# A change to a kernel

A Trainium2 kernel in raw Bass. Each change is traced through the code before it is run; then its result is given, and at the end why.

## The inputs

The reference program's inputs, by name, type and shape:

~~~text
x: float32 [4, 2048, 512]
ctx_1024: float32 [4, 77, 512]
g_xattn: float32 [1]
g_ffn: float32 [1]
L0_ffn_W: float32 [512, 512]
L0_ffn_b: float32 [512]
L0_ffn_lora_down: float32 [4, 100]
L0_ffn_lora_up: float32 [50, 4]
L0_ffn_down_aux: float32 [100, 512]
L0_ffn_up_aux: float32 [512, 50]
~~~

## The kernel

This version passes the check below. Lines that stand in the diff are not repeated here, as marked.

~~~python
from contextlib import ExitStack
import concourse.bass as bass
from concourse import mybir
F32 = mybir.dt.float32
F32R = mybir.dt.float32r
ALU = mybir.AluOpType
ACT = mybir.ActivationFunctionType
AX = mybir.AxisListType
P = 128
EPS = 1e-5
# ... lines 11 to 17 stand in the diff
    U = low_out.shape[0]
    LQ = 32
    KC = D // P
    TB = S // P
    T = B * TB
    HB = XRING
# ... lines 24 to 32 stand in the diff
        def sb(name, shape, dt=F32):
            return stack.enter_context(nc.sbuf_tensor(name, shape, dt))
        def ps(name, shape, dt=F32):
            return stack.enter_context(nc.psum_tensor(name, shape, dt))
        def sem(name):
            return stack.enter_context(nc.semaphore(name))
# ... lines 39 to 46 stand in the diff
        up_st = sb("up_st", [LR, D], F32R)
        dn_st = sb("dn_st", [LR, D], F32R)
        dn_bn = sb("dn_bn", [LR, 6])
        dn_mv = sb("dn_mv", [LR, 2])
        w_rows = sb("w_rows", [P, KC, D])
        w_cent = sb("w_cent", [P, KC, D])
        w_bn = sb("w_bn", [P, 2, 6])
        w_mv = sb("w_mv", [P, 2, 2])
        w_nmean = sb("w_nmean", [P, 2])
        wc = sb("wc", [P, KC, 2, D + VP], F32R)
        c_rows = sb("c_rows", [V, D])
        c_bn = sb("c_bn", [V, 6])
        c_mv = sb("c_mv", [V, 2])
        c_cent = sb("c_cent", [V, D])
# ... lines 61 to 103 stand in the diff
        ld_b, ld_gates, ld_in, ld_out, ld_ctx = (sem(n) for n in ("ld_b", "ld_gates", "ld_in", "ld_out", "ld_ctx"))
        zeroed, ident_ok, tg_ok, biasg_ok = (sem(n) for n in ("zeroed", "ident_ok", "tg_ok", "biasg_ok"))
        low_mm, dn_own, dn_ok, up_hi_ok, up_ok = (sem(n) for n in ("low_mm", "dn_own", "dn_ok", "up_hi_ok", "up_ok"))
        w_centred = [sem(f"w_centred{i}") for i in range(2)]
        w_own, w_nmean_ok, w_tr, w_hi_ok, w_lo_ok = (sem(n) for n in ("w_own", "w_nmean_ok", "w_tr", "w_hi_ok", "w_lo_ok"))
# ... lines 109 to 198 stand in the diff
                sp.dma_start(out_units[T // UNIT - 1][:, n, :], o_sb[:, t % ORING, :]).then_inc(st_o[-1], 16)
            for i, s in enumerate(st_o):
                sp.wait_ge(s, 16 * (T // ORING) + (16 * (UNIT - 1) if i == len(st_o) - 1 else 0))
        @block.gpsimd
        def _(pool):
            pool.memset(ident[:, :], 0.0).then_inc(ident_ok, 1)
            pool.memset(half_neg[:, :], -0.5).then_inc(ident_ok, 1)
            pool.memset(eps[:, :], EPS).then_inc(ident_ok, 1)
# ... lines 207 to 214 stand in the diff
                    if first(t - 1, 1):
                        pool.wait_ge(biasg_ok, 1)
                    pool.wait_ge(x1_ready, t)
# ... lines 218 to 243 stand in the diff
            act.dma_start(c_rows[:, :], ctx_in[0]).then_inc(ld_ctx, 16)
            act.dma_start(b_row[:, D:D + 2], b_gates[D:D + 2].partition_broadcast(P)).then_inc(ld_gates, 16)
# ... lines 246 to 256 stand in the diff
                act.activation(v_hi[:, D:2 * D], cw_ps(n), ACT.Copy, scale=tg[0:V, 0:1]).then_inc(v_hi_ok, 1)
            def prep(n, k):
                if k == TURN:
# ... lines 260 to 314 stand in the diff
            for i in range(2):
                act.activation(w_cent[:, 2 + i, :], w_rows[:, 2 + i, :], ACT.Copy, scale=-1.0 / D,
                               accum_out=w_nmean[:, i:i + 1]).then_inc(w_nmean_ok, 1)
            act.wait_ge(low_mm, 2)
            act.activation(up_st[:, :], c_ps[0:LR, :], ACT.Copy).then_inc(up_hi_ok, 1)
            for i in range(2):
# ... lines 321 to 327 stand in the diff
                act.activation(wc[:, c, 0, 0:D], w_bank(c), ACT.Copy, scale=tg[:, 1:2]).then_inc(w_hi_ok, 1)
                if c == 0:
                    prep(0, TURN)
            ctx_rows_hi(0)
            ctx_columns(0)
# ... lines 333 to 339 stand in the diff
            pe.matmul(a_ps[0:LR, :], low_in_sb[:, 0:LR], low_in_sb[:, LR:LR + D], start=True, stop=True)\
                .then_inc(low_mm, 1)
            pe.wait_ge(ld_out, 16)
            pe.matmul(c_ps[0:LR, :], low_out_sb[:, 0:LR], low_out_sb[:, LR:LR + D], start=True, stop=True)\
                .then_inc(low_mm, 1)
# ... lines 345 to 351 stand in the diff
                    for c in range(KC):
                        mm = pe.transpose(ct_ps[:, c, :], c_cent[:, c * P:(c + 1) * P], ident[0:V, 0:V])
# ... lines 354 to 431 stand in the diff
                    o = 2 * half + i
                    for c in range(KC):
                        pe.matmul(w_bank(c)[:, o * P:(o + 1) * P], w_cent[:, o, c * P:(c + 1) * P], ident[:, :],
# ... lines 435 to 441 stand in the diff
            for c in range(KC):
                pe.matmul(w_bank(c), dn_st[:, c * P:(c + 1) * P], up_st[:, :], start=False, stop=True,
# ... lines 444 to 453 stand in the diff
                dve.scalar_tensor_tensor(out=v_lo[:, 0:D], in0=c_rows[:, :], scalar=tg[0:V, 0:1],
                                         in1=v_hi[:, 0:D].bitcast(F32), op0=ALU.mult, op1=ALU.subtract)\
                    .then_inc(v_lo_ok, 1)
            def ctx_mean(n):
                dve.bn_aggr(c_mv[:, :], c_bn[:, :]).then_inc(c_own, 1)
            def prep(n, k):
                if k == STATS:
                    dve.wait_ge(ld_ctx, 16 * n + 16)
                    dve.bn_stats(c_bn[:, :], c_rows[:, :]).then_inc(c_own, 1)
                if k == ROWS:
                    ctx_rows_lo(n)
                    ctx_mean(n)
                if k == CENTRE:
                    dve.wait_ge(c_own, 2 * n + 2)
                    dve.tensor_scalar(c_cent[:, :], c_rows[:, :], c_mv[:, 0:1], None, ALU.subtract)\
                        .then_inc(c_centred, 1)
                if k == TURN:
                    dve.wait_ge(ct_hi_ok, n + 1)
                    dve.tensor_tensor(ct[:, 1, :, :], ct_ps, ct[:, 0, :, :].bitcast(F32), ALU.subtract)\
                        .then_inc(ct_lo_ok, 1)
                if k == TAKE:
                    dve.wait_ge(v_hi_ok, 2 * n + 2)
# ... lines 476 to 491 stand in the diff
                if not first(t, 2):
                    dve.wait_ge(var1_ready, t - 1)
                    dve.wait_ge(x1b_ready, t - 1)
# ... lines 495 to 559 stand in the diff
            for c in range(2):
                dve.wait_ge(w_own, c + 1)
                dve.bn_aggr(w_mv[:, c, :], w_bn[:, c, :]).then_inc(w_own, 1)
            for c in range(2):
                dve.wait_ge(w_own, 2 + c + 1)
                dve.tensor_scalar(w_cent[:, c, :], w_rows[:, c, :], w_mv[:, c, 0:1], None, ALU.subtract)\
                    .then_inc(w_centred[0], 1)
            dve.wait_ge(low_mm, 1)
            dve.bn_stats(dn_bn[:, :], a_ps[0:LR, :]).then_inc(dn_own, 1)
            dve.wait_ge(dn_own, 1)
            dve.bn_aggr(dn_mv[:, :], dn_bn[:, :]).then_inc(dn_own, 1)
            dve.wait_ge(dn_own, 2)
            dve.tensor_scalar(dn_st[:, :], a_ps[0:LR, :], dn_mv[:, 0:1], None, ALU.subtract).then_inc(dn_own, 1)
            dve.wait_ge(dn_own, 3)
            dve.scalar_tensor_tensor(out=dn_st[2 * LQ:LR, :], in0=a_ps[2 * LQ:LR, :], scalar=dn_mv[2 * LQ:LR, 0:1],
                                     in1=dn_st[2 * LQ:LR, :].bitcast(F32), op0=ALU.subtract, op1=ALU.subtract)\
                .then_inc(dn_ok, 1)
            dve.wait_ge(up_hi_ok, 1)
            dve.tensor_tensor(up_st[LQ:2 * LQ, :], c_ps[LQ:2 * LQ, :], up_st[LQ:2 * LQ, :].bitcast(F32),
                              ALU.subtract).then_inc(up_ok, 1)
            prep(0, STATS)
# ... lines 581 to 587 stand in the diff
                dve.scalar_tensor_tensor(out=wc[:, c, 1, 0:D], in0=w_bank(c), scalar=tg[:, 1:2],
                                         in1=wc[:, c, 0, 0:D].bitcast(F32), op0=ALU.mult, op1=ALU.subtract)\
                    .then_inc(w_lo_ok, 1)
                if c == 0:
# ... lines 592 to 605 stand in the diff
    import concourse.bacc as bacc
    from concourse.bass_utils import run_bass_kernel_spmd
    nc = bacc.Bacc("TRN2", target_bir_lowering=False, num_devices=1)
    def thrice(a):
        wide = np.zeros((a.shape[0], 64 + a.shape[1]), a.dtype)
# ... lines 611 to 618 stand in the diff
    }
    arrays, args = {}, []
    for name, a in ins.items():
        arrays[f"in_{name}"] = np.ascontiguousarray(a)
        args.append(nc.dram_tensor(f"in_{name}", arrays[f"in_{name}"].shape, mybir.dt.from_np(arrays[f"in_{name}"].dtype),
                                   kind="ExternalInput").ap())
    out = nc.dram_tensor("out", x.shape, F32, kind="ExternalOutput").ap()
    build_kernel(nc, *args, out)
    r = run_bass_kernel_spmd(nc, [arrays], core_ids=[0])
    return r.results[0]["out"]
~~~

## The check

Each version is built for the chip and then run in the instruction-level simulator with its race detector on. The run must end, and the outputs must be finite and agree with the reference within bounds. A version can fail by a data race, a semaphore race, a deadlock, NaN or inf, wrong values, a read of memory that it has not written, or a refusal by the build. The simulator fills memory that was never written with NaN and refuses most reads of bytes that still belong to an earlier tile.

## Change 1, to the kernel above

~~~diff
--- before.py
+++ after.py
@@ -11,7 +11,8 @@
 XRING = 8
 UNIT = 2
 ORING = 4
-def build_kernel(nc, x, ctx_in, W, b_gates, low_in, low_out, out):
+TRING = 4
+def build_kernel(nc, x, xt_in, ctx_in, W, b_gates, low_in, low_out, out):
     B, S, D = x.shape
     V = ctx_in.shape[1]
     LR = low_in.shape[1] - D
@@ -24,9 +25,11 @@
     STATS, ROWS, CENTRE, TURN, PRODUCT, TAKE, SWITCH = HB, HB + 1, HB + 2, HB + 3, HB + 4, HB + 5, 2 * HB - 1
     H = D // 2
     VP = V + 1
-    CUT = V - 32
-    K2 = V + CUT
-    assert TB == 2 * HB and 2 * K2 >= 3 * V and K2 <= P and D == 512
+    Q = P // 2
+    R = V - Q
+    K0 = 96 + R
+    DMAS = 5
+    assert TB == 2 * HB and V + R <= 96 and D == 512
     x_units = x.rearrange("b (u p n) d -> (b u) p n d", p=P, n=UNIT)
     out_units = out.rearrange("b (u p n) d -> (b u) p n d", p=P, n=UNIT)
     with ExitStack() as stack:
@@ -39,8 +42,8 @@
         ident = sb("ident", [P, P])
         b_row = sb("b_row", [P, D + 2])
         tg = sb("tg", [P, 2])
-        half_neg = sb("half_neg", [P, 1])
-        eps = sb("eps", [P, 1])
+        half_neg = sb("half_neg", [P, 2])
+        eps = sb("eps", [P, 2])
         bias_g = sb("bias_g", [P, D])
         low_in_sb = sb("low_in_sb", [low_in.shape[0], LR + D])
         low_out_sb = sb("low_out_sb", [U, LR + D])
@@ -61,43 +64,47 @@
         ct = sb("ct", [P, 2, KC, V], F32R)
         v_hi = sb("v_hi", [V, 2 * D], F32R)
         v_lo = sb("v_lo", [V, 2 * D], F32R)
-        stacks = sb("stacks", [K2, 2, 2, 2 * D], F32R)
+        stacks = sb("stacks", [P, 2, 2, 2 * D], F32R)
         x_sb = sb("x_sb", [P, XRING, D])
-        xT = sb("xT", [P, 2, 2, KC, P], F32R)
+        xt_raw = sb("xt_raw", [P, XRING // UNIT, UNIT, KC, P])
+        xT = sb("xT", [P, TRING, 2, KC, P], F32R)
         bn = sb("bn", [P, 2, 6])
-        mv = sb("mv", [P, 4, 2])
-        var_eps = sb("var_eps", [P, 4])
-        rstd = sb("rstd", [P, 4])
+        stat = sb("stat", [P, 4, 3])
+        stat_eps = sb("stat_eps", [P, 4, 2])
+        rs = sb("rs", [P, 4, 2])
         s_max = sb("s_max", [P, 2])
         neg_max = sb("neg_max", [P, 2])
-        expd = sb("expd", [P, 2, V])
+        expd = sb("expd", [P, 2, Q + V])
         e_sum = sb("e_sum", [P, 2])
         e_inv = sb("e_inv", [P, 2])
-        p_ext = sb("p_ext", [P, 4 * V])
-        pT = sb("pT", [K2, 2, P], F32R)
+        p_ext = sb("p_ext", [P, 2, 2 * V])
+        pT = sb("pT", [P, 2, 2, P], F32R)
         x1 = sb("x1", [P, 2, D])
         x1_sum = sb("x1_sum", [P, 2])
         x1_nmean = sb("x1_nmean", [P, 2])
         squares = sb("squares", [P, D])
-        x1_var = sb("x1_var", [P, 4])
-        var1_eps = sb("var1_eps", [P, 4])
-        rstd1 = sb("rstd1", [P, 4])
-        y_sb = sb("y_sb", [P, 4, D])
         x1_bias = sb("x1_bias", [P, 4, D])
         o_sb = sb("o_sb", [P, ORING, D])
-        y_ps = ps("y_ps", [P, 2, 2, D])
+        y_ps = ps("y_ps", [P, 6, D])
         a_ps = ps("a_ps", [P, D])
-        xt_ps = ps("xt_ps", [P, 2, KC, P])
         c_ps = ps("c_ps", [P, D])
         ct_ps = c_ps[:, 0:KC * V].rearrange("p (c v) -> p c v", c=KC)
-        def scores(j):
-            return y_ps[:, j, 1, H:H + V]
-        def p_transposed(j):
-            return y_ps[0:K2, j, 0, H:D].rearrange("p (s r) -> p s r", s=2)
+        def y_half(k, h):
+            return y_ps[:, (k % 2, 2 + k % 4)[h], :]
+        def y_both(k):
+            lo, hi = k % 2, 2 + k % 4
+            return y_ps[:, lo:hi + 1:hi - lo, 0:H]
+        def scores(k):
+            return y_half(k, 1)[:, H:H + V]
+        def p_transposed(k):
+            return y_half(k, 0)[:, H:H + P]
+        def twice(k):
+            e = expd[:, k % 2, 0:1]
+            return bass.AP(tensor=e.tensor, offset=e.offset, ap=[e.ap[0], [Q, 2], [1, V]])
         def cw_ps(n):
-            return a_ps[0:V, :] if isinstance(n, int) else c_ps[0:V, :]
+            return a_ps[0:V, :] if n == 0 else c_ps[0:V, :]
         def w_bank(c):
-            return y_ps[:, c // 2, c % 2, :]
+            return y_ps[:, 2 + c, :]
         ld_x = [sem(f"ld_x{i}") for i in range(XRING // UNIT)]
         st_o = [sem(f"st_o{i}") for i in range(ORING // UNIT)]
         ld_w = [sem(f"ld_w{i}") for i in range(2)]
@@ -109,90 +116,89 @@
         c_own, c_centred, c_tr, ct_hi_ok, ct_lo_ok = (sem(n) for n in ("c_own", "c_centred", "c_tr", "ct_hi_ok", "ct_lo_ok"))
         c_cols, cw_mm, v_hi_ok, v_lo_ok = (sem(n) for n in ("c_cols", "cw_mm", "v_hi_ok", "v_lo_ok"))
         stacked = [sem(f"stacked{i}") for i in range(2)]
-        xt_ready, xh_ready, xl_ready, x_done = (sem(n) for n in ("xt_ready", "xh_ready", "xl_ready", "x_done"))
-        bn_ok, mv_ready, rs_own, rstd_ready = (sem(n) for n in ("bn_ok", "mv_ready", "rs_own", "rstd_ready"))
-        max_own, nmax_ready, exp_done, inv_own, hi_own, p_ready = (
-            sem(n) for n in ("max_own", "nmax_ready", "exp_done", "inv_own", "hi_own", "p_ready"))
-        s_ready, pt_ready, pT_ready, a_ready, y_ready, y_right_ok, y_left_ok = (
-            sem(n) for n in ("s_ready", "pt_ready", "pT_ready", "a_ready", "y_ready", "y_right_ok", "y_left_ok"))
+        ld_xt = [sem(f"ld_xt{i}") for i in range(XRING // UNIT)]
+        xh_ready, xl_ready, x_done = (sem(n) for n in ("xh_ready", "xl_ready", "x_done"))
+        bn_ok, mv_ready, rs_own, rs_ready = (sem(n) for n in ("bn_ok", "mv_ready", "rs_own", "rs_ready"))
+        max_own, nmax_ready, exp_done, inv_ready, p_ready = (
+            sem(n) for n in ("max_own", "nmax_ready", "exp_done", "inv_ready", "p_ready"))
+        expd_ok = sem("expd_ok")
+        s_ready, pt_ready, pT_hi, pT_lo, a_ready, y_ready = (
+            sem(n) for n in ("s_ready", "pt_ready", "pT_hi", "pT_lo", "a_ready", "y_ready"))
         last_x1b_ready = sem("last_x1b_ready")
-        x1_ready, nmean_ready, var1_ready, x1b_ready, rs1_own, rstd1_ready, out_ready = (
-            sem(n) for n in ("x1_ready", "nmean_ready", "var1_ready", "x1b_ready", "rs1_own", "rstd1_ready", "out_ready"))
-        def all_tiles(eng, step, prep):
-            for k in range(0, HB):
-                step(k, k)
-            with eng.Fori(0, B - 1) as n:
-                for k in range(HB, 2 * HB):
-                    step(n * TB + k, k)
-                    prep(n + 1, k)
-                for k in range(2 * HB, 3 * HB):
-                    step(n * TB + k, k)
-            for k in range(HB, 2 * HB + 1):
-                step((B - 1) * TB + k, k)
+        x1_ready, nmean_ready, var1_ready, x1b_ready, out_ready = (
+            sem(n) for n in ("x1_ready", "nmean_ready", "var1_ready", "x1b_ready", "out_ready"))
+        def all_tiles(step, prep):
+            for t in range(T + 1):
+                step(t, t)
+                if t % TB >= HB and t < T - TB:
+                    prep(t // TB + 1, t % TB)
+        def switches(t, k):
+            return t % TB == k and t < T - TB
         def real(t):
-            return not isinstance(t, int) or 0 <= t < T
-        def tail(t):
-            return isinstance(t, int) and t == T - 1
+            return 0 <= t < T
         def first(t, n):
-            return isinstance(t, int) and t < n
+            return t < n
         def x_landed(eng, t, k):
             eng.wait_ge(ld_x[k % XRING // UNIT], 16 * (unit_turn(t, k, XRING) + 1))
+        def xt_landed(eng, t, k):
+            eng.wait_ge(ld_xt[k % XRING // UNIT], 16 * (unit_turn(t, k, XRING) + 1))
         def unit_turn(t, k, ring):
-            return t // ring if isinstance(t, int) else (t - k % ring) // ring
+            return t // ring
         block = stack.enter_context(nc.Block())
         def load_w(eng, half):
             eng.dma_start(w_rows[:, 2 * half:2 * half + 2, :],
                           W.rearrange("(c p) d -> p c d", p=P)[:, 2 * half:2 * half + 2, :]).then_inc(ld_w[half], 16)
         @block.sync
         def _(sp):
-            def ready(v):
-                return v if isinstance(v, int) else sp.snap(v)
             def load_x(u, slot):
                 sp.dma_start(x_sb[:, UNIT * slot:UNIT * slot + UNIT, :],
-                             x_units[bass.ds(u, 1)].rearrange("o p n d -> p (o n) d")).then_inc(ld_x[slot], 16)
+                             x_units[u:u + 1].rearrange("o p n d -> p (o n) d")).then_inc(ld_x[slot], 16)
+            def load_xt(u, slot):
+                sp.dma_start(xt_raw[:, slot:slot + 1, :, :, :].rearrange("p o n c r -> p (o n c r)"),
+                             xt_in[u:u + 1].rearrange("o p e -> p (o e)")).then_inc(ld_xt[slot], 16)
             def load_ctx(n):
-                sp.dma_start(c_rows[:, :], ctx_in[bass.ds(n, 1)].rearrange("o v d -> (o v) d")).then_inc(ld_ctx, 16)
+                sp.dma_start(c_rows[:, :], ctx_in[n:n + 1].rearrange("o v d -> (o v) d")).then_inc(ld_ctx, 16)
             def stack_rows(n, part):
-                if isinstance(n, int):
+                if n == 0:
                     sp.wait_ge(zeroed, 1)
                 else:
                     sp.wait_ge(y_ready, TB * n - (HB if part == 0 else 0))
                 sp.wait_ge(v_hi_ok, 2 * n + 2)
                 hi, lo, to = v_hi[:, :].bitcast(F32), v_lo[:, :].bitcast(F32), stacks[:, part, :, :].bitcast(F32)
-                for rows, source in ((to[V:K2, 0, :], hi[0:CUT, :]), (to[0:V - CUT, 1, :], hi[CUT:V, :]),
-                                     (to[V - CUT:2 * V - CUT, 1, :], hi)):
+                for rows, source in ((to[0:V, 0, :], hi), (to[96:K0, 0, :], hi[Q:V, :]), (to[0:Q, 1, :], hi[0:Q, :])):
                     sp.dma_start(rows, source).then_inc(stacked[part], 16)
                 sp.wait_ge(v_lo_ok, 2 * n + 2)
-                sp.dma_start(to[0:V, 0, :], lo).then_inc(stacked[part], 16)
-            def unit(u, k, load):
-                o, i = k % (ORING // UNIT), k % (XRING // UNIT)
-                u = ready(u)
-                u_load = ready(u + XRING // UNIT) if load else None
+                for rows, source in ((to[V:V + R, 0, :], lo[Q:V, :]), (to[Q:P, 1, :], lo[0:Q, :])):
+                    sp.dma_start(rows, source).then_inc(stacked[part], 16)
+            def unit(u):
+                o, i, later = u % (ORING // UNIT), u % (XRING // UNIT), u + XRING // UNIT
                 sp.wait_ge(out_ready, UNIT * u + UNIT)
-                sp.dma_start(out_units[bass.ds(u, 1)].rearrange("o p n d -> p (o n) d"),
-                             o_sb[:, UNIT * o:UNIT * o + UNIT, :]).then_inc(st_o[o], 16)
-                if load:
-                    load_x(u_load, i)
+                sp.dma_start(out_units[u].rearrange("p n d -> p (n d)"),
+                             o_sb[:, UNIT * o:UNIT * o + UNIT, :].rearrange("p n d -> p (n d)")).then_inc(st_o[o], 16)
+                if later < T // UNIT:
+                    load_x(later, i)
+                    sp.wait_ge(xl_ready, UNIT * u + UNIT)
+                    load_xt(later, i)
             sp.dma_start(low_in_sb[:, :], low_in).then_inc(ld_in, 16)
             sp.dma_start(low_out_sb[:, :], low_out).then_inc(ld_out, 16)
             load_w(sp, 1)
+            load_xt(0, 0)
             load_x(0, 0)
             for u in range(1, XRING // UNIT):
+                load_xt(u, u)
                 load_x(u, u)
             for part in range(2):
                 stack_rows(0, part)
             NU = TB // UNIT
-            with sp.Fori(0, B - 1) as n:
-                for k in range(NU):
+            for u in range(B * NU - 1):
+                n, k = u // NU, u % NU
+                if n < B - 1:
                     if k == 1:
-                        n_load = ready(n + 1)
                         sp.wait_ge(v_lo_ok, 2 * n + 2)
-                        load_ctx(n_load)
+                        load_ctx(n + 1)
                     if k >= NU - 2:
                         stack_rows(n + 1, k - (NU - 2))
-                    unit(n * NU + k, k, True)
-            for k in range(NU - 1):
-                unit((B - 1) * NU + k, k, k < NU - XRING // UNIT)
+                unit(u)
             for n in range(UNIT):
                 t = T - UNIT + n
                 sp.wait_ge(out_ready, t + 1)
@@ -207,8 +213,12 @@
             pool.wait_ge(ident_ok, 3)
             pool.affine_select(out=ident[:, :], in_=ident[:, :], compare_op=ALU.not_equal, fill=1.0,
                                base=0, pattern=[[-1, P]], channel_multiplier=1).then_inc(ident_ok, 1)
-            pool.memset(stacks[:, :, 1, :].bitcast(F32), 0.0).then_inc(zeroed, 1)
+            pool.memset(stacks[:, :, 0, :].bitcast(F32), 0.0).then_inc(zeroed, 1)
             pool.memset(wc[:, :, :, D + V:D + VP].bitcast(F32), 0.0).then_inc(zeroed, 1)
+            def x_lo(t, k):
+                pool.wait_ge(xh_ready, t + 1)
+                pool.tensor_tensor(xT[:, k % TRING, 1, :, :], xt_raw[:, k % XRING // UNIT, k % UNIT, :, :],
+                                   xT[:, k % TRING, 0, :, :].bitcast(F32), ALU.subtract).then_inc(xl_ready, 1)
             def step(t, k):
                 if real(t - 1) and real(t):
                     j, q = (k - 1) % 2, (k - 1) % 4
@@ -218,26 +228,24 @@
                     if not first(t, 5):
                         pool.wait_ge(out_ready, t - 4)
                     pool.tensor_tensor(x1_bias[:, q, :], x1[:, j, :], bias_g[:, :], ALU.add).then_inc(x1b_ready, 1)
-                if real(t - 1):
-                    q = (k - 1) % 4
+                if not real(t):
+                    if real(t + 2):
+                        x_lo(t + 2, k + 2)
+                q, a, b = (k + 2) % 4, 0 if real(t + 2) else 1, 2 if real(t - 1) else 1
+                if real(t - 1):
                     pool.wait_ge(var1_ready, t)
-                    pool.tensor_tensor(var1_eps[:, q:q + 1], x1_var[:, q:q + 1], eps[:, :], ALU.add)\
-                        .then_inc(rs1_own, 1)
-                    pool.wait_ge(rs1_own, t)
-                    pool.tensor_tensor(rstd1[:, q:q + 1], var1_eps[:, q:q + 1], half_neg[:, :], ALU.pow)\
-                        .then_inc(rstd1_ready, 1)
                 if real(t + 2):
-                    q = (k + 2) % 4
                     pool.wait_ge(mv_ready, t + 3)
-                    pool.tensor_tensor(var_eps[:, q:q + 1], mv[:, q, 1:2], eps[:, :], ALU.add).then_inc(rs_own, 1)
-                    pool.wait_ge(rs_own, t + 3)
-                    pool.tensor_tensor(rstd[:, q:q + 1], var_eps[:, q:q + 1], half_neg[:, :], ALU.pow)\
-                        .then_inc(rstd_ready, 1)
+                pool.tensor_tensor(stat_eps[:, q, a:b], stat[:, q, 1 + a:1 + b], eps[:, a:b], ALU.add).then_inc(rs_own, 1)
+                pool.wait_ge(rs_own, t + 3)
+                pool.tensor_tensor(rs[:, q, a:b], stat_eps[:, q, a:b], half_neg[:, a:b], ALU.pow).then_inc(rs_ready, 1)
+                if real(t) and real(t + 2):
+                    x_lo(t + 2, k + 2)
             def prep(n, k):
                 pass
             for k in (-2, -1):
                 step(k, k)
-            all_tiles(pool, step, prep)
+            all_tiles(step, prep)
         @block.scalar
         def _(act):
             load_w(act, 0)
@@ -246,11 +254,11 @@
             act.dma_start(b_row[:, 0:D], b_gates[0:D].partition_broadcast(P)).then_inc(ld_b, 16)
             def ctx_rows_hi(n):
                 act.wait_ge(ld_ctx, 16 * n + 16)
-                if isinstance(n, int):
+                if n == 0:
                     act.wait_ge(tg_ok, 1)
                 else:
                     for s in stacked:
-                        act.wait_ge(s, 64 * n)
+                        act.wait_ge(s, 16 * DMAS * n)
                 act.activation(v_hi[:, 0:D], c_rows[:, :], ACT.Copy, scale=tg[0:V, 0:1]).then_inc(v_hi_ok, 1)
             def ctx_product_hi(n):
                 act.wait_ge(cw_mm, n + 1)
@@ -260,55 +268,56 @@
                     act.wait_ge(c_tr, n + 1)
                     act.activation(ct[:, 0, :, :], ct_ps, ACT.Copy).then_inc(ct_hi_ok, 1)
             def ctx_columns(n):
-                if isinstance(n, int):
+                if n == 0:
                     act.wait_ge(zeroed, 2)
                 else:
                     act.wait_ge(s_ready, TB * n)
                 act.wait_ge(ct_lo_ok, n + 1)
                 for part in range(2):
                     act.activation(wc[:, :, part, D:D + V], ct[:, part, :, :].bitcast(F32), ACT.Copy).then_inc(c_cols, 1)
-            def evacuate(t, k):
-                act.wait_ge(y_ready, t + 1)
-                if not first(t, 4):
-                    act.wait_ge(out_ready, t - 3)
-                act.activation(y_sb[:, k % 4, H:D], y_ps[:, k % 2, 1, 0:H], ACT.Copy).then_inc(y_right_ok, 1)
-                act.activation(y_sb[:, k % 4, 0:H], y_ps[:, k % 2, 0, 0:H], ACT.Copy).then_inc(y_left_ok, 1)
+            def x_hi(t, k):
+                xt_landed(act, t, k)
+                if not first(t, TRING):
+                    act.wait_ge(x_done, t - TRING + 1)
+                act.activation(xT[:, k % TRING, 0, :, :], xt_raw[:, k % XRING // UNIT, k % UNIT, :, :], ACT.Copy)\
+                    .then_inc(xh_ready, 1)
+            def p_hi(t, k):
+                act.wait_ge(pt_ready, t + 1)
+                act.activation(pT[0:96, k % 2, 0, :], p_transposed(k)[0:96, :], ACT.Copy).then_inc(pT_hi, 1)
+                act.activation(pT[Q:P, k % 2, 1, :], p_transposed(k)[0:Q, :], ACT.Copy).then_inc(pT_hi, 1)
+            def exponents(t, k):
+                j = k % 2
+                act.wait_ge(nmax_ready, t + 1)
+                if first(t, 1):
+                    act.wait_ge(expd_ok, 1)
+                act.activation(expd[:, j, 0:V], scores(k), ACT.Exp, bias=neg_max[:, j:j + 1],
+                               scale=rs[:, k % 4, 0:1], accum_out=e_sum[:, j:j + 1]).then_inc(exp_done, 1)
+            def probabilities(t, k):
+                j = k % 2
+                act.wait_ge(inv_ready, t + 1)
+                act.activation(p_ext[:, j, :].rearrange("p (a v) -> p a v", a=2), twice(k), ACT.Copy,
+                               scale=e_inv[:, j:j + 1]).then_inc(p_ready, 1)
             def variance(t, k):
+                s = (k + 3) % 4
                 act.wait_ge(nmean_ready, t + 1)
-                if not first(t, 1):
-                    act.wait_ge(var1_ready, t)
                 act.activation(squares[:, :], x1[:, k % 2, :], ACT.Square, bias=x1_nmean[:, k % 2:k % 2 + 1],
-                               scale=D ** -0.5, accum_out=x1_var[:, k % 4:k % 4 + 1]).then_inc(var1_ready, 1)
+                               scale=D ** -0.5, accum_out=stat[:, s, 2:3]).then_inc(var1_ready, 1)
             def step(t, k):
                 if real(t - 1):
-                    act.wait_ge(pt_ready, t)
-                    if not first(t, 2):
-                        act.wait_ge(y_ready, t - 1)
-                    act.activation(pT[:, :, :], p_transposed((k - 1) % 2), ACT.Copy).then_inc(pT_ready, 1)
-                if tail(t - 1):
-                    evacuate(t - 2, k - 2)
-                    variance(t - 2, k - 2)
-                if real(t + 1):
-                    j = (k + 1) % 2
-                    act.wait_ge(xt_ready, t + 2)
-                    if not first(t, 1):
-                        act.wait_ge(x_done, t)
-                    act.activation(xT[:, j, 0, :, :], xt_ps[:, j, :, :], ACT.Copy).then_inc(xh_ready, 1)
-                if k == SWITCH and not isinstance(t, int):
-                    ctx_columns((t - k) // TB + 1)
-                if real(t - 1) and not tail(t):
-                    evacuate(t - 1, k - 1)
+                    p_hi(t - 1, k - 1)
+                if switches(t, SWITCH):
+                    ctx_columns(t // TB + 1)
                 if real(t):
-                    j = k % 2
-                    act.wait_ge(nmax_ready, t + 1)
-                    act.activation(expd[:, j, :], scores(j), ACT.Exp, bias=neg_max[:, j:j + 1],
-                                   scale=rstd[:, k % 4:k % 4 + 1], accum_out=e_sum[:, j:j + 1]).then_inc(exp_done, 1)
-                if real(t - 1) and not tail(t):
+                    exponents(t, k)
+                    probabilities(t, k)
+                if real(t - 1):
                     variance(t - 1, k - 1)
-                if k == STATS and not isinstance(t, int):
-                    ctx_rows_hi((t - k) // TB + 1)
-                if k == TAKE and not isinstance(t, int):
-                    ctx_product_hi((t - k) // TB + 1)
+                if real(t + 2):
+                    x_hi(t + 2, k + 2)
+                if switches(t, STATS):
+                    ctx_rows_hi(t // TB + 1)
+                if switches(t, TAKE):
+                    ctx_product_hi(t // TB + 1)
             act.wait_ge(ld_gates, 16)
             act.activation(tg[:, :], b_row[:, D:D + 2], ACT.Tanh).then_inc(tg_ok, 1)
             act.wait_ge(ld_w[1], 16)
@@ -321,7 +330,8 @@
                 act.wait_ge(w_nmean_ok, i + 1)
                 act.activation(w_cent[:, 2 + i, :], w_rows[:, 2 + i, :], ACT.Identity, bias=w_nmean[:, i:i + 1])\
                     .then_inc(w_centred[1], 1)
-            step(-1, -1)
+            for k in (0, 1):
+                x_hi(k, k)
             act.wait_ge(tg_ok, 1)
             for c in range(KC):
                 act.wait_ge(w_tr, c + 1)
@@ -333,7 +343,7 @@
             ctx_product_hi(0)
             act.wait_ge(ld_b, 16)
             act.activation(bias_g[:, :], b_row[:, 0:D], ACT.Copy, scale=tg[:, 1:2]).then_inc(biasg_ok, 1)
-            all_tiles(act, step, prep)
+            all_tiles(step, prep)
         @block.tensor
         def _(pe):
             pe.wait_ge(ld_in, 16)
@@ -345,7 +355,7 @@
             def prep(n, k):
                 if k == TURN:
                     pe.wait_ge(c_centred, n + 1)
-                    if isinstance(n, int):
+                    if n == 0:
                         pe.wait_ge(up_ok, 1)
                     else:
                         pe.wait_ge(v_lo_ok, 2 * n)
@@ -354,78 +364,69 @@
                     mm.then_inc(c_tr, 1)
                 if k == PRODUCT:
                     pe.wait_ge(ct_hi_ok, n + 1)
-                    if not isinstance(n, int):
+                    if n:
                         pe.wait_ge(ct_lo_ok, n + 1)
                     m = 0
                     for c in range(KC):
                         for lhs, rhs in ((0, 0), (0, 1), (1, 0)):
-                            if isinstance(n, int) and lhs == 1 and c == 0:
+                            if n == 0 and lhs == 1 and c == 0:
                                 pe.wait_ge(ct_lo_ok, 1)
-                            if isinstance(n, int) and lhs == 0:
+                            if n == 0 and lhs == 0:
                                 pe.wait_ge(w_lo_ok if rhs else w_hi_ok, c + 1)
                             mm = pe.matmul(cw_ps(n), ct[:, lhs, c, :], wc[:, c, rhs, 0:D],
                                            start=(m == 0), stop=(m == 3 * KC - 1))
                             m += 1
                     mm.then_inc(cw_mm, 1)
-            def x_transposes(t, k):
-                x_landed(pe, t, k)
-                if not first(t, 2):
-                    pe.wait_ge(xl_ready, t - 1)
-                for c in range(KC):
-                    mm = pe.transpose(xt_ps[:, k % 2, c, :], x_sb[:, k % XRING, c * P:(c + 1) * P], ident[:, :])
-                mm.then_inc(xt_ready, 1)
             def x_product(t, k, h, chunks):
                 n = H if h == 0 else H + VP
                 for c in chunks:
                     for part, w in ((0, 0), (0, 1), (1, 0)):
-                        mm = pe.matmul(y_ps[:, k % 2, h, 0:n], xT[:, k % 2, part, c, :], wc[:, c, w, h * H:h * H + n],
+                        mm = pe.matmul(y_half(k, h)[:, 0:n], xT[:, k % TRING, part, c, :], wc[:, c, w, h * H:h * H + n],
                                        start=(c == 0 and part == 0 and w == 0),
                                        stop=(c == KC - 1 and part == 1), skip_group_check=True)
                 if c == KC - 1:
                     mm.then_inc(s_ready if h == 1 else x_done, 1)
-            def p_transposes(t, k):
+            def p_transpose(t, k):
                 pe.wait_ge(p_ready, t + 1)
-                for s in range(2):
-                    mm = pe.matmul(p_transposed(k % 2)[:, s, :], p_ext[:, s * K2:(s + 1) * K2], ident[:, :],
-                                   is_transpose=True, start=False, stop=True, skip_group_check=True)
-                mm.then_inc(pt_ready, 1)
+                pe.matmul(p_transposed(k)[0:96, :], p_ext[:, k % 2, 0:96], ident[:, :],
+                          is_transpose=True, start=False, stop=True, skip_group_check=True).then_inc(pt_ready, 1)
             def p_product(t, k):
-                pe.wait_ge(pT_ready, t + 1)
+                pe.wait_ge(pT_hi, 2 * t + 2)
+                pe.wait_ge(pT_lo, 2 * t + 2)
                 pair = k % TB // HB
                 if k % HB == 0:
-                    pe.wait_ge(stacked[pair], 64 * (t // TB + 1) if isinstance(t, int) else 4 * (t - k % TB + TB))
+                    pe.wait_ge(stacked[pair], 16 * DMAS * (t // TB + 1))
                 if not first(t, 1):
                     pe.wait_ge(x1_ready, t)
+                rows = (K0, P)
                 for s in range(2):
-                    mm = pe.matmul(a_ps[:, :], pT[:, s, :], stacks[:, pair, s, 0:D], start=(s == 0), stop=(s == 1))
+                    mm = pe.matmul(a_ps[:, :], pT[0:rows[s], k % 2, s, :], stacks[0:rows[s], pair, s, 0:D],
+                                   start=(s == 0), stop=(s == 1))
                 mm.then_inc(a_ready, 1)
                 for h in (1, 0):
                     for s in range(2):
-                        mm = pe.matmul(y_ps[:, k % 2, h, 0:H], pT[:, s, :], stacks[:, pair, s, D + h * H:D + (h + 1) * H],
+                        mm = pe.matmul(y_half(k, h)[:, 0:H], pT[0:rows[s], k % 2, s, :],
+                                       stacks[0:rows[s], pair, s, D + h * H:D + (h + 1) * H],
                                        start=False, stop=(s == 1), skip_group_check=True)
                 mm.then_inc(y_ready, 1)
             def step(t, k):
                 if real(t):
                     pe.wait_ge(xl_ready, t + 1)
-                    if not first(t, 2):
-                        pe.wait_ge(y_right_ok, t - 1)
+                    if not first(t, 4):
+                        pe.wait_ge(out_ready, t - 3)
                     if k % TB == 0:
-                        pe.wait_ge(c_cols, 2 * (t // TB) + 2 if isinstance(t, int) else (t + TB) // (TB // 2))
-                    x_product(t, k, 1, range(KC - 1))
-                if real(t - 1):
-                    p_transposes(t - 1, k - 1)
-                if real(t + 1):
-                    x_transposes(t + 1, k + 1)
+                        pe.wait_ge(c_cols, 2 * (t // TB) + 2)
+                    x_product(t, k, 1, range(0, 2))
+                if real(t - 1):
+                    p_transpose(t - 1, k - 1)
                 if real(t):
-                    x_product(t, k, 1, range(KC - 1, KC))
-                if real(t - 1) and not tail(t):
+                    x_product(t, k, 1, range(2, KC))
+                if real(t - 1):
                     p_product(t - 1, k - 1)
                 if real(t):
                     if not first(t, 2):
-                        pe.wait_ge(y_left_ok, t - 1)
+                        pe.wait_ge(out_ready, t - 1)
                     x_product(t, k, 0, range(KC))
-                if tail(t):
-                    p_product(t - 1, k - 1)
             def w_transposes(half):
                 for i in range(2):
                     pe.wait_ge(w_centred[half], i + 1)
@@ -435,7 +436,6 @@
                                   is_transpose=True, start=(o == 0), stop=False, skip_group_check=True)
             pe.wait_ge(ident_ok, 4)
             w_transposes(0)
-            step(-1, -1)
             w_transposes(1)
             pe.wait_ge(dn_ok, 1)
             pe.wait_ge(up_ok, 1)
@@ -444,10 +444,10 @@
                           skip_group_check=True).then_inc(w_tr, 1)
             prep(0, TURN)
             prep(0, PRODUCT)
-            all_tiles(pe, step, prep)
+            all_tiles(step, prep)
         @block.vector
         def _(dve):
-            dve.memset(p_ext[:, :], 0.0).then_inc(hi_own, 1)
+            dve.memset(expd[:, :, :], 0.0).then_inc(expd_ok, 1)
             def ctx_rows_lo(n):
                 dve.wait_ge(c_own, 2 * n + 1)
                 dve.wait_ge(v_hi_ok, 2 * n + 1)
@@ -476,16 +476,19 @@
                     dve.scalar_tensor_tensor(out=v_lo[:, D:2 * D], in0=cw_ps(n), scalar=tg[0:V, 0:1],
                                              in1=v_hi[:, D:2 * D].bitcast(F32), op0=ALU.mult, op1=ALU.subtract)\
                         .then_inc(v_lo_ok, 1)
-            p_pair = p_ext[:, :].rearrange("p (a v) -> p a v", a=2)[:, :, 0:V].bitcast(F32R)
-            def x_transposed_lo(t, k):
-                dve.wait_ge(xh_ready, t + 1)
-                dve.tensor_tensor(xT[:, k % 2, 1, :, :], xt_ps[:, k % 2, :, :], xT[:, k % 2, 0, :, :].bitcast(F32),
-                                  ALU.subtract).then_inc(xl_ready, 1)
             def row_stats(t, k):
                 x_landed(dve, t, k)
                 dve.bn_stats(bn[:, k % 2, :], x_sb[:, k % XRING, :]).then_inc(bn_ok, 1)
-            def row_mean_var(t, k):
-                dve.bn_aggr(mv[:, k % 4, :], bn[:, k % 2, :]).then_inc(mv_ready, 1)
+                dve.wait_ge(bn_ok, t + 1)
+                dve.bn_aggr(stat[:, k % 4, 0:2], bn[:, k % 2, :]).then_inc(mv_ready, 1)
+            def maxima(t, k):
+                j = k % 2
+                dve.wait_ge(s_ready, t + 1)
+                dve.reduce_max(s_max[:, j:j + 1], scores(k), AX.X).then_inc(max_own, 1)
+                dve.wait_ge(max_own, t + 1)
+                dve.wait_ge(rs_ready, t + 1)
+                dve.tensor_scalar(neg_max[:, j:j + 1], s_max[:, j:j + 1], rs[:, k % 4, 0:1], -1.0,
+                                  ALU.mult, ALU.mult).then_inc(nmax_ready, 1)
             def x1_rows(t, k):
                 j = k % 2
                 dve.wait_ge(a_ready, t + 1)
@@ -495,65 +498,54 @@
                 dve.scalar_tensor_tensor(out=x1[:, j, :], in0=a_ps[:, :], scalar=1.0, in1=x_sb[:, k % XRING, :],
                                          op0=ALU.mult, op1=ALU.add, accum_out=x1_sum[:, j:j + 1])\
                     .then_inc(x1_ready, 1)
+            def x1_mean(t, k):
+                j = k % 2
                 dve.wait_ge(x1_ready, t + 1)
                 dve.tensor_scalar(x1_nmean[:, j:j + 1], x1_sum[:, j:j + 1], -D ** -1.5, None, ALU.mult)\
                     .then_inc(nmean_ready, 1)
-            def probabilities(t, k):
+            def inverse(t, k):
                 j = k % 2
                 dve.wait_ge(exp_done, t + 1)
-                dve.reciprocal(e_inv[:, j:j + 1], e_sum[:, j:j + 1]).then_inc(inv_own, 1)
-                dve.wait_ge(inv_own, t + 1)
-                if first(t, 1):
-                    dve.wait_ge(hi_own, 1)
-                else:
-                    dve.wait_ge(pt_ready, t)
-                dve.tensor_scalar(p_pair, expd[:, j:j + 1, :].to_broadcast([P, 2, V]), e_inv[:, j:j + 1], None,
-                                  ALU.mult).then_inc(hi_own, 1)
-                dve.wait_ge(hi_own, t + 2)
-                dve.scalar_tensor_tensor(out=p_ext[:, V:2 * V].bitcast(F32R), in0=expd[:, j, :],
-                                         scalar=e_inv[:, j:j + 1], in1=p_ext[:, 0:V],
-                                         op0=ALU.mult, op1=ALU.subtract).then_inc(p_ready, 1)
+                dve.reciprocal(e_inv[:, j:j + 1], e_sum[:, j:j + 1]).then_inc(inv_ready, 1)
+            def p_lo(t, k):
+                j, r = k % 2, p_transposed(k)
+                dve.wait_ge(pT_hi, 2 * t + 1)
+                dve.tensor_tensor(pT[0:Q, j, 1, :], r[0:Q, :], pT[0:Q, j, 0, :].bitcast(F32), ALU.subtract)\
+                    .then_inc(pT_lo, 1)
+                dve.tensor_tensor(pT[96:K0, j, 0, :], r[Q:V, :], pT[Q:V, j, 0, :].bitcast(F32), ALU.subtract)\
+                    .then_inc(pT_lo, 1)
             def output(t, k):
                 q = k % 4
-                dve.wait_ge(y_left_ok, t + 1)
-                dve.wait_ge(rstd1_ready, t + 1)
-                if isinstance(t, int) and t == T - 1:
+                dve.wait_ge(y_ready, t + 1)
+                dve.wait_ge(rs_ready, t + 4)
+                if t == T - 1:
                     dve.wait_ge(last_x1b_ready, 1)
                 else:
                     dve.wait_ge(x1b_ready, t + 1)
                 if not first(t, ORING):
                     dve.wait_ge(st_o[q // UNIT], 16 * unit_turn(t, k, ORING))
-                dve.scalar_tensor_tensor(out=o_sb[:, q, :], in0=y_sb[:, q, :], scalar=rstd1[:, q:q + 1],
-                                         in1=x1_bias[:, q, :], op0=ALU.mult, op1=ALU.add).then_inc(out_ready, 1)
+                dve.scalar_tensor_tensor(out=o_sb[:, q, :].rearrange("p (h d) -> p h d", h=2), in0=y_both(k),
+                                         scalar=rs[:, (k + 3) % 4, 1:2],
+                                         in1=x1_bias[:, q, :].rearrange("p (h d) -> p h d", h=2),
+                                         op0=ALU.mult, op1=ALU.add).then_inc(out_ready, 1)
             def step(t, k):
-                j, i = k % 2, (k - 1) % 2
                 if real(t):
-                    dve.wait_ge(s_ready, t + 1)
-                    dve.reduce_max(s_max[:, j:j + 1], scores(j), AX.X).then_inc(max_own, 1)
-                    dve.wait_ge(max_own, t + 1)
-                    dve.wait_ge(rstd_ready, t + 1)
-                    dve.tensor_scalar(neg_max[:, j:j + 1], s_max[:, j:j + 1], rstd[:, k % 4:k % 4 + 1], -1.0,
-                                      ALU.mult, ALU.mult).then_inc(nmax_ready, 1)
-                if real(t + 1):
-                    x_transposed_lo(t + 1, k + 1)
-                if real(t - 1) and not tail(t):
+                    maxima(t, k)
+                if real(t - 1):
                     x1_rows(t - 1, k - 1)
                 if real(t):
-                    probabilities(t, k)
-                if tail(t):
-                    x1_rows(t - 1, k - 1)
+                    inverse(t, k)
+                if real(t - 1):
+                    x1_mean(t - 1, k - 1)
                 if real(t + 2):
                     row_stats(t + 2, k + 2)
-                if real(t + 2):
-                    dve.wait_ge(bn_ok, t + 3)
-                if real(t - 2):
-                    if not real(t):
-                        dve.wait_ge(out_ready, T - 4)
-                        dve.tensor_tensor(x1_bias[:, (k - 1) % 4, :], x1[:, i, :], bias_g[:, :], ALU.add)\
-                            .then_inc(last_x1b_ready, 1)
-                    output(t - 2, k - 2)
-                if real(t + 2):
-                    row_mean_var(t + 2, k + 2)
+                if not real(t):
+                    dve.tensor_tensor(x1_bias[:, (k - 1) % 4, :], x1[:, (k - 1) % 2, :], bias_g[:, :], ALU.add)\
+                        .then_inc(last_x1b_ready, 1)
+                if real(t):
+                    p_lo(t, k)
+                if real(t - 1):
+                    output(t - 1, k - 1)
             dve.wait_ge(ld_w[0], 16)
             for c in range(2):
                 dve.bn_stats(w_bn[:, c, :], w_rows[:, c, :]).then_inc(w_own, 1)
@@ -581,7 +573,6 @@
             dve.wait_ge(c_own, 1)
             ctx_mean(0)
             prep(0, CENTRE)
-            x_transposed_lo(0, 0)
             dve.wait_ge(tg_ok, 1)
             for c in range(KC):
                 dve.wait_ge(w_hi_ok, c + 1)
@@ -592,14 +583,9 @@
                     prep(0, TURN)
             ctx_rows_lo(0)
             row_stats(0, 0)
-            dve.wait_ge(bn_ok, 1)
-            row_mean_var(0, 0)
             prep(0, TAKE)
             row_stats(1, 1)
-            dve.wait_ge(bn_ok, 2)
-            row_mean_var(1, 1)
-            all_tiles(dve, step, prep)
-            output(T - 1, TB - 1)
+            all_tiles(step, prep)
 def kernel(x, ctx_1024, g_xattn, g_ffn, L0_ffn_W, L0_ffn_b, L0_ffn_lora_down, L0_ffn_lora_up,
            L0_ffn_down_aux, L0_ffn_up_aux):
     import numpy as np
@@ -611,8 +597,11 @@
         for q in range(3):
             wide[:, 32 * q:32 * q + a.shape[1]] = a
         return wide
+    b, n, d = x.shape
+    xt = np.reshape(x, (b * n // (UNIT * 128), 128, UNIT, d // 128, 128))
+    xt = np.reshape(np.transpose(xt, (0, 4, 2, 3, 1)), (b * n // (UNIT * 128), 128, UNIT * d))
     ins = {
-        "x": x, "ctx": ctx_1024, "w": L0_ffn_W,
+        "x": x, "xt": xt, "ctx": ctx_1024, "w": L0_ffn_W,
         "b_gates": np.concatenate([L0_ffn_b, g_xattn, g_ffn]),
         "low_in": np.concatenate([thrice(np.transpose(L0_ffn_lora_down)), L0_ffn_down_aux], axis=1),
         "low_out": np.concatenate([thrice(L0_ffn_lora_up), np.transpose(L0_ffn_up_aux)], axis=1),
~~~

### Trace

1. Hunks in order.
- Signature gains `xt_in`, and `TRING = 4` is new.
- Constants are now Q=64, R=V-64, K0=96+R, DMAS=5.
- `half_neg` and `eps` get two columns. `stacks` and `pT` reach 128 partitions, and `pT` gets two slots. `xt_raw` is new, `xT` has 4 slots, and `stat`/`stat_eps`/`rs` replace the two variance sets. `expd` widens and `y_sb` goes.
- PSUM: `y_ps` takes 6 banks and `xt_ps` goes. The helpers `y_half`, `y_both` and `w_bank` move banks.
- Semaphores: `ld_xt`, `expd_ok`, `pT_hi`, `pT_lo`, `inv_ready` and `rs_ready` come in.
- Loops are unrolled in Python.
- SP loads x transposed and stacks with five DMAs. Pool computes the low part of x and a joint power. ACT rounds x and p, and scales p. PE does one p transpose. DVE takes the low part of p and reads y from PSUM.
- The host builds `xt`.

2. Space. PSUM is 6+1+1 = 8 banks, all of it. SBUF grows by about 17 KiB per partition (`xt_raw` 16, `xT` 8, `y_sb` minus 8, `pT` 1). The large tensors add to roughly 155 KiB, well under 208.

3. Host layout. x is reshaped (unit, p, n, c, r) and transposed to (unit, r, n, c, p). Partition r is the inner feature and `[n, c, p]` matches `xt_raw[:, slot, n, c, :]`. `x_units` uses the same row order u, p, n. The lhsT is [feature, row], which is right. Each row is UNIT*d = 1024 elements.

4. Do the stacked products match? The old assertions bound V to 64..80; take V=77, so R=13, K0=109. `twice` reads expd[0:77] and expd[64:141]. The columns 77..140 come only from `dve.memset(expd...)`, guarded by `expd_ok`. So p_ext[0:96] = p[0:77], p[64:77], six zeros.
After the transpose, pT slot 0 holds hi p, hi p[64:77], zeros, and rows 96:109 hold lo p[64:77]. Slot 1 holds lo p[0:64] and hi p[0:64]. Stacks slot 0 holds hi v, lo v[64:77], zeros (memset), hi v[64:77]. Slot 1 holds hi v[0:64], lo v[0:64]. Every hi·hi, hi·lo and lo·hi term occurs once. `rows = (K0, P)` reads only written rows.

5. Accumulation bits. x_product(t,0) starts in bank t%2 and clears its bits. The transpose then uses columns 256:384 with `start=False`, so it overwrites. p_product adds to columns 0:256, whose bits are set. Bank 2+t%4 is begun by x_product(t,1). `y_both` for k=0..3 gives banks (0,2), (1,3), (0,4), (1,5), matching `y_half`.

6. Statistics. Pool step -2 makes rs_own 1 and waits for 1. Step 1 uses slot 3, columns 0:2: var of tile 3 and var1 of tile 0, since `variance` writes (0+3)%4. rs_ready is then 4, and output(0) waits for 4. In step T, a=1 and b=2, the count is T+3, and output(T-1) waits T+3. Reuse of `rs` at step t follows var1_ready t, which is behind exponents(t-2), and mv_ready, which is behind the old output.

7. Could DVE's early `p_lo(t)` deadlock? DVE step t waits pT_hi 2t+1, produced in ACT step t+1. That needs pt_ready t+1 from PE step t+1, which needs xl_ready t+2 (Pool step t-1), out_ready t-2 (DVE step t-3 or earlier ends) and p_ready t+1. ACT step t needs maxima(t), inverse(t) and x1_mean(t-1), all before p_lo in DVE step t. PE step t needs pT_lo 2t and out_ready t-1, both from DVE step t-1. No cycle.
At t=11, ACT's TURN needs c_tr from PE after step 11, and c_centred came after DVE step 10. PE's PRODUCT after step 12 needs ct_lo_ok, given after DVE step 11. ctx_product_hi in ACT step 13 needs cw_mm, already issued. At t=15 ctx_columns waits s_ready 16n, which PE step 15 gives before p_product. These progress.

8. SP. stacked[pair] receives 5*16 = 80 per context, and both waits use `16 * DMAS`. Part 0 waits y_ready 16n-8 and part 1 waits 16n, the last readers of each. load_xt for unit u+4 waits xl_ready 2u+2, so both readers of the slot are finished. The last unit keeps its two DMAs, and the st_o[-1] total is still T/4+1 increments of 16.

9. Removed waits. ACT no longer waits y_ready before writing `pT`. Slot t%2 was last read by p_product(t-2): y_ready t-1 gates output(t-2), then DVE maxima(t), nmax_ready, exponents(t), p_hi(t). It is closed by that chain.
ACT no longer waits var1_ready before rewriting `squares`. Pool step t-1 waits it, rs_ready t+2 gates output(t-2), and that precedes maxima(t). In step T nmean_ready carries it.
The dropped out_ready T-4 before the last `x1_bias` is covered through PE's out_ready waits and a_ready. xT slot reuse: x_hi waits x_done t-3, the matmuls of tile t-4.

10. PSUM sharing. x_product(t,1) waits out_ready t-3 for its bank, four tiles back. x_product(t,0) waits out_ready t-1. p_product waits pT_hi and pT_lo at 2t+2, so no reader is active. w_bank 2..5 are read before PE passes w_lo_ok.
One pair remains. ACT's second `p_hi` reads p_transposed(k)[0:Q], while DVE waits only pT_hi 2t+1 and reads `r[0:Q, :]` in the same bank and quadrants. The Trainium skill's PSUM page counts simultaneous reads by ScalarE and VectorE in one bank and quadrant as a collision. The bytes are only read by both, and the writes are disjoint (pT[64:128] slot 1 against pT[0:64] slot 1 and pT[96:109] slot 0). It is a true hardware hazard. Whether the check's detector counts two reads is not shown.

11. Operand legality. DVE's `p_lo` takes one PSUM and one SBUF input. Starts 0, 64 and 96 are quadrant starts. Pool's x_lo touches only SBUF. DVE output has one PSUM input over two banks, which the Trainium skill's advanced page permits on trn2. `twice` stays inside its slot of `expd` (141 elements) and steps only along the partition.

12. Weighing. Values, counts, initialisation and progress all close. The sole open place is the read-against-read overlap of step 10, possible on a schedule and the first fault if counted. For ordinary data hazards, the riskiest new access is the pT rewrite, closed by `dve.wait_ge(y_ready, t + 1)` in output and the nmax_ready wait. The forecast is a pass, with a bank conflict as the main alternative.

Verdict before the run: it passes the check (chance of passing: 61 in 100).

### Result

The version failed with a data race.

~~~text
PsumBankConflict: PSUM bank conflict (core 0): DVE READ(y_ps) and the earlier Activation READ(y_ps) both use PSUM bank 0, partitions 0-31, and nothing orders them: the earlier instruction is Activation instruction #27 and engine DVE is only synchronized with Activation instructions through #26.
Prior Instruction I-991 : ACT Activation out=[dt.float32r@pT_set+32896:[[512, 64], [1, 128]]] in=[dt.float32@y_ps_set+256:[[3072, 64], [1, 128]], 0, 1, 0] func=ActivationFunctionType.Copy  update:S[pT_hi]++1
Current Instruction I-4403 : DVE TensorTensor wait:S[pT_hi]>=1 out=[dt.float32r@pT_set+128:[[512, 64], [1, 128]]] in=[dt.float32@y_ps_set+256:[[3072, 64], [1, 128]], dt.float32@pT_set:[[512, 64], [1, 128]]] op=AluOpType.subtract  update:S[pT_lo]++1
~~~

## Trying a fix

Step 10 found it: `I-991` is `p_hi`'s second activation, ACT #27, and `I-4403` is `p_lo`'s first subtract, reading bank 0 for tile 0. Its wait `S[pT_hi]>=1` covers ACT only through #26. The wait has to count both reads, 2t+2.

~~~diff
--- before.py
+++ after.py
@@ -510,5 +510,5 @@
             def p_lo(t, k):
                 j, r = k % 2, p_transposed(k)
-                dve.wait_ge(pT_hi, 2 * t + 1)
+                dve.wait_ge(pT_hi, 2 * t + 2)
                 dve.tensor_tensor(pT[0:Q, j, 1, :], r[0:Q, :], pT[0:Q, j, 0, :].bitcast(F32), ALU.subtract)\
                     .then_inc(pT_lo, 1)
~~~

Two activations per tile increment `pT_hi`, so 2t+2 puts both DVE reads after both ACT reads of the bank. ACT issues the second activation directly after the first with no wait between, so no new cycle arises and no space is used. The other PSUM sharings are closed by `nmax_ready`, `y_ready`, `out_ready` or the context counts. The remaining risk is another fault, later in the run, that this first one hid. Chance of passing: 83 in 100.

The patched version passed the check.

The run confirms that the check passes once both `pT_hi` increments are counted; the patched version was not run on a chip. The patch cures the fault. It gives up the overlap between ACT's second `p_hi` read and the start of `p_lo`. The forecast's list of what closes "the other PSUM sharings" is incomplete: `a_ps` is guarded by `dve.wait_ge(a_ready, t + 1)` and `pe.wait_ge(x1_ready, t)`. No other printed place needs this repair.

## Why change 1 failed

The Trainium skill's PSUM page decides the case: ScalarE and VectorE may not use one bank and 32-partition quadrant at once, even when both only read. Before the change DVE did not read `p_transposed` at all. It took the low part of p from `expd` and `p_ext` in SBUF, and ACT alone read the transposed p.

A chip would be harmed when the reads overlap. The PSUM page measured ScalarE-read against VectorE-read as a collision that ends with status 1004 and mostly gives the colliding readers wrong data. Overlap is likely here, since the first read's completion frees DVE while ACT goes on to its second read with no wait between; this was not run on a chip.

The trace in hindsight. Step 10 found the exact pair and its rule, then left it open with "Whether the check's detector counts two reads is not shown". Step 12 ranked it as merely "possible on a schedule" and forecast a pass. The check's list names data races without saying whether a PSUM bank conflict between two reads is one; the result shows that it is reported as one. The order is missing for every tile, whatever the timing. With the page counting reads against reads, that was enough to weigh a failure above a pass. That the bytes "are only read by both" does not excuse the pair under a bank and quadrant rule.

Step 7 has a slip. `out_ready` t-2 comes from `output(t-3)`, which runs in DVE step t-2, not "step t-3 or earlier". That is still before DVE step t, so its conclusion of no cycle on this wait stands, and the patched version ran to its end.

To carry over. When a change lets one engine start on the first of two increments, check which PSUM bank and quadrants the second producer instruction still reads or writes. Unordered accesses to one bank and quadrant by two of TensorE, ScalarE and VectorE are a fault, even when both only read.
